# A change to a kernel

A Trainium2 kernel in raw Bass. Each change is traced through the code before it is run; then its result is given, and at the end why.

## The inputs

From the reference program:

~~~python
kernel_name = 'mk_vit_tower_d2_tok_img256_r4_281842'
~~~

The reference program's inputs, by name, type and shape:

~~~text
x: float32 [16, 64, 128, 64]
L0_tok_W: float32 [64, 1152]
L0_attn_qkv_w: float32 [192, 64]
L0_attn_qkv_b: float32 [192]
L0_attn_proj_w: float32 [64, 64]
L0_attn_proj_b: float32 [64]
L0_attn_bias_table: float32 [104]
L0_ffn_route_id: int32 [64]
L0_ffn_Wi: float32 [128, 64]
L0_ffn_bi: float32 [128]
L0_ffn_Wr: float32 [2, 16, 128, 128]
L0_ffn_br: float32 [2, 16, 128]
L0_ffn_Ws: float32 [2, 1, 128, 128]
L0_ffn_bs: float32 [2, 1, 128]
L0_ffn_Wo: float32 [64, 128]
L0_ffn_bo: float32 [64]
L1_attn_qkv_w: float32 [192, 64]
L1_attn_proj_w: float32 [64, 64]
L1_attn_proj_b: float32 [64]
L1_ffn_Wg: float32 [64, 8]
L1_ffn_bg: float32 [8]
L1_ffn_W1: float32 [8, 64, 128]
L1_ffn_b1: float32 [8, 128]
L1_ffn_W2: float32 [8, 128, 64]
L1_ffn_b2: float32 [8, 64]
~~~

## The kernel

This version passes the check below. Parts that the changes do not touch are left out, as marked.

~~~python
from contextlib import ExitStack
import concourse.bass as bass
from concourse import mybir
F32 = mybir.dt.float32
BF16 = mybir.dt.bfloat16
I32 = mybir.dt.int32
ALU = mybir.AluOpType
ACT = mybir.ActivationFunctionType
AX = mybir.AxisListType
B, C, T, V_LEN = 16, 64, 128, 64
N_TOK = 1024
P = 128
JT = N_TOK // P
H, HD = 8, 8
HID = 128
E = 8
G = 4
EPS = 1e-5
PARTS = 3
PROD = PARTS * PARTS * HD
WINDOW = 7
K_MAX = 96
K_NAT = 96
K_ALL = K_MAX + PARTS
UNITS = 16
PV_TILES = ((), (-4, -3, -2, -1), (), (), (), (0, 1, 2, 3), (), ())
HEAD_GROUPS = [(0, 1, 2), (3, 4, 5), (6, 7)]
UNIT = [(h, half) for hs in HEAD_GROUPS for half in (0, 1) for h in hs]
ACC_OF, ACC_FIRST, ACC_LAST = {}, set(), {}
# ... lines 30 to 36 left out
N_ACC = 6
ROWS_H = HD + 1
TILES = 8
RING_USES = TILES + 1
DMA_QK = (PARTS + 1) * PARTS * 16
SIDE_BANKS = {
# ... lines 43 to 46 left out
class Lin:
    def __init__(self, k, c):
        self.k, self.c = k, c
    def __add__(self, n):
        return Lin(self.k + n.k, self.c + n.c) if isinstance(n, Lin) else Lin(self.k, self.c + n)
    __radd__ = __add__
    def __sub__(self, n):
        return self + (-n)
    def __mul__(self, n):
        return Lin(self.k * n, self.c * n)
    __rmul__ = __mul__
def side_parts(stages):
    for name, b, *more in stages:
        n = 6 if name == "CR" else max(len(SIDE_BANKS.get(name, ())), 1)
        for k in range(n):
            yield (name, b, k, k == n - 1, *more)
def side_schedule(r, f1, f2, f3, first=False):
    at = {(s, t): [] for s in range(2 * UNITS) for t in range(TILES)}
    def put(s, t, name, b, *more, every=2):
        for k, part in enumerate(side_parts([(name, b, *more)])):
            n = TILES * s + t + every * k
            at[n // TILES, n % TILES].append(part)
    def middle_of(b, n):
        for dn, name, *more in ((0, "COMB"), (4, "CR"), (18, "PROJ", 0), (21, "LN1", "a"),
                                (26, "LN2", "a"), (27, "BO"), (35, "TR", "a"), (40, "H1"), (45, "L0"),
                                (51, "L1"), (57, "WO"), (60, "LN1", "1"), (66, "LN2", "1"),
                                (75, "TR", "1"), (81, "QK", 1), (87, "QV", 1)):
            put(0, n + dn, name, b, *more, every=3 if name == "COMB" else 2)
    if first:
        middle_of(r, 4)
        put(9, 0, "HO0", r + 1)
        put(12, 4, "SCR", r, 1)
        put(12, 3, "VC", r, 1, 0)
        put(13, 2, "RL", r, 1, 0)
    else:
        put(0, 2, "SCR", r, 1)
        put(0, 3, "VC", r, 1, 0)
        put(2, 0, "RL", r, 1, 0)
    if f2:
        put(0, 4, "LX", r + 2, 0)
    if f1:
        put(1, 0, "COMB", r - 1, every=3)
        put(1, 4, "CR", r - 1)
        put(3, 3, "PROJ", r - 1, 1)
        put(3, 4, "LN1", r - 1, "m")
        put(4, 1, "LN2", r - 1, "m")
        put(5, 1, "TR", r - 1, "m")
        put(5, 6, "GATE", r - 1)
        put(6, 0, "GT", r - 1)
        put(6, 5, "RANK", r - 1)
        put(7, 3, "MT", r - 1)
        for e in range(E):
# ... lines 99 to 102 left out
    if f2:
        put(3, 3, "TOKA", r + 2)
        put(4, 0, "LX", r + 2, 1)
        put(5, 5 if first else 4, "TOKB", r + 2)
        put(10 if first else 6, 3 if first else 4, "TOKC", r + 2)
        put(16, 2, "LN1", r + 2, "0")
        put(17, 2, "LN2", r + 2, "0")
# ... lines 110 to 113 left out
        put(21, 7, "SCR", r + 2, 0)
        put(23, 0, "RL", r + 2, 0, UNITS)
        put(29, 0, "HO0", r + 2)
    if f3:
# ... lines 118 to 121 left out
    for parts in at.values():
        banks = [SIDE_BANKS[x[0]][x[2]] for x in parts if x[0] in SIDE_BANKS]
        assert len(banks) == len(set(banks)), parts
    return at
def program_phases():
    start = [("TOKA", 0), ("LX", 0, 1), ("TOKB", 0), ("TOKC", 0), ("LN1", 0, "0"),
             ("LN2", 0, "0"), ("TR", 0, "0"), ("QK", 0, 0), ("QV", 0, 0), ("SCR", 0, 0),
             ("VC", 0, 0, 0), ("RL", 0, 0, 0), ("HO0", 0)]
    first = {(s, t): [] for s in range(UNITS) for t in range(TILES)}
    for s, *stages in ((0, ("LX", 1, 0)), (3, ("TOKA", 1), ("LX", 1, 1)), (5, ("TOKB", 1)),
# ... lines 132 to 134 left out
        for k, part in enumerate(side_parts(stages)):
            first[s, 2 * k].append(part)
    middle = [("VC", 1, 0, UNITS), ("RL", 1, 0, UNITS)]
    last = side_schedule(B - 1, True, False, False)
    tail = [x for s in range(UNITS, 2 * UNITS) for t in range(TILES) for x in last.pop((s, t))
            if x[0] != "HO1"]
    v_last = UNITS + 2 * UNITS * (B - 1)
    late = [("SCR", B - 1, 1), ("VC", B - 1, 1, v_last), ("RL", B - 1, 1, v_last)]
    for s in last:
        last[s] = [x for x in last[s] if x[0] not in ("SCR", "VC", "RL")]
    end = tail + list(side_parts([("HO1", B - 1)]))
    f1 = side_schedule(B, True, False, False)
    end += [x for s in sorted(f1) for x in f1[s] if x[0] not in ("SCR", "VC", "RL", "HO1")]
    r = Lin(1, 0)
    return [
        ("serial", None, 0, 0, list(side_parts(start))),
        ("units", (0, 0), 0, 0, first),
        ("serial", None, UNITS, 1, list(side_parts(middle))),
        ("pair", 0, UNITS, 1, side_schedule(0, False, True, True, True)),
        ("pair", 1, 3 * UNITS, 1, side_schedule(1, True, True, True)),
        ("loop", r, Lin(2 * UNITS, UNITS), 1, side_schedule(r, True, True, True)),
        ("pair", B - 2, UNITS + 2 * UNITS * (B - 2), 1, side_schedule(B - 2, True, False, True)),
        ("serial", None, v_last, 2, list(side_parts(late))),
        ("units", (1, B - 1), v_last, 2, last),
        ("serial", None, v_last + UNITS, 2, end),
    ]
LOOP_FROM, LOOP_TO = 2, B - 2
def side_counts(side, before):
    found, now = {}, dict(before)
    steps = side if isinstance(side, dict) else {(0, 0): side}
    for s in sorted(steps):
        for n, (name, _, k, is_last, *_) in enumerate(steps[s]):
            found[s, n] = dict(now)
            if is_last:
                now[name] = now.get(name, 0) + 1
            if name in SIDE_BANKS:
                bank = f"bank{SIDE_BANKS[name][k]}"
                now[bank] = now.get(bank, 0) + 1
    return found, now
NAMES = ["LX", "TOKA", "TOKB", "TOKC", "LN1", "LN2", "TR", "QK", "QV", "SCR", "VC", "RL", "HO0", "HO1",
# ... lines 175 to 189 left out
def unit_of(kind, it, s):
    if kind == "units":
        return it[0], it[1], s
    if s < UNITS:
        return 0, it + 1, s
    if s < 2 * UNITS:
        return 1, it, s - UNITS
    return 0, it + 2, s - 2 * UNITS
def tower_kernel(nc, x, w_dft, dft, const, onehot, qk_w, v_w, pw, qk_scale, wi, routed, shared, wo, bo,
                 table, route, wg, w1, b2, w2, out):
    with ExitStack() as ctx:
        def sb(name, shape, dt=F32):
            return ctx.enter_context(nc.sbuf_tensor(name, shape, dt))
        def bank(name):
            return ctx.enter_context(nc.psum_tensor(name, [P, 512], F32))
        def sem(name):
            return ctx.enter_context(nc.semaphore(name))
        QA = [sb(f"q_rows{a}", [K_ALL, H, N_TOK], BF16) for a in (0, 1)]
        KA = [sb(f"k_rows{a}", [K_ALL, H, N_TOK], BF16) for a in (0, 1)]
        VZ = [sb(f"v_padded{a}", [P, JT, H, 32]) for a in (0, 1)]
# ... lines 210 to 218 left out
        AB = sb("patch_halves", [P, N_TOK])
# ... lines 220 to 222 left out
        XT = sb("ln_rows", [P, N_TOK])
        QF = sb("qk_f32", [P, N_TOK])
        PT = sb("qk_parts", [P, PARTS, N_TOK], BF16)
        Vn = sb("v_natural", [P, JT, 64])
        rec = sb("reciprocals", [P, 512])
        OT = sb("attn_rows", [P, N_TOK])
        WC = sb("group_weights", [P, G, 2, HID + 1])
        WS = sb("shared_weights", [P, 2, HID + 1])
        HE = sb("hidden", [P, 2, N_TOK])
# ... lines 232 to 238 left out
        CT = sb("const", [P, n_const])
        ident, comb = CT[:, 0:P], [CT[:, P * (g + 1):P * (g + 2)] for g in range(3)]
        at = 4 * P
# ... lines 242 to 246 left out
        WQK = [sb(f"w_qk{a}", [P, P]) for a in (0, 1)]
        WV = [sb(f"w_v{a}", [P, 64]) for a in (0, 1)]
        WP = [sb(f"w_proj{a}", [P, 64]) for a in (0, 1)]
        scl = sb("qk_scale", [P, 1])
        WI = sb("w_in", [P, HID])
        WO = sb("w_out", [P, 64])
        bob = sb("b_out", [P, 64])
        WG = sb("w_gate", [P, E])
# ... lines 255 to 260 left out
        scr = [nc.dram_tensor(f"q_scratch{a}", (PARTS, 64, N_TOK), BF16, kind="Internal").ap()
               for a in (0, 1)]
        scr_k = [nc.dram_tensor(f"k_scratch{a}", (H, PARTS, HD, N_TOK), BF16, kind="Internal").ap()
                 for a in (0, 1)]
        NAT = [bank("nat0"), bank("nat1"), bank("nat2")]
        ST = [bank("st0"), bank("st1")]
        ACC = bank("acc")
        SIDE = [bank("side0"), bank("side1")]
        s_dft = sem("dft_in")
        s_dma, s_dve, s_pool, s_pe, s_act = (sem(n) for n in
                                             ("set_dma", "set_dve", "set_pool", "set_pe", "set_act"))
        nat_ready, nat_free, negm_ready = sem("nat_ready"), sem("nat_free"), sem("negm_ready")
        mchain, parts_ready, mrow_ready = sem("mchain"), sem("parts_ready"), sem("mrow_ready")
        maxrow_in = [sem("maxrow_in0"), sem("maxrow_in1")]
# ... lines 275 to 290 left out
        PHASES = counted_phases()
        block = ctx.enter_context(nc.Block())
        def counter(reg):
            def at(n):
                if isinstance(n, Lin):
                    if n.k:
                        assert n.k * LOOP_FROM + n.c > 0 and n.k > 0, (n.k, n.c)
                        return reg[0] * n.k + n.c
                    n = n.c
                return max(n, 0)
            return at
        def run_phases(eng, reg, body):
            for kind, it, v0, grp, side, found in PHASES:
                if kind == "loop":
                    with eng.Fori(LOOP_FROM, LOOP_TO) as r:
                        reg[0] = r
                        body("pair", it, v0, grp, side, found)
                else:
                    body(kind, it, v0, grp, side, found)
        def boundaries(kind, grp, v0, it):
            steps = UNITS if kind == "units" else 2 * UNITS
            starts = kind == "units" or it == 0 and not isinstance(it, Lin)
            ends = kind == "units" or (not isinstance(it, Lin) and it == B - 2)
            return steps, starts, ends
        def vc_index(a, b):
            if a == 1:
                return 2 * b + 3 if isinstance(b, Lin) or b < B - 1 else 2 * b + 2
            return 2 * b if isinstance(b, Lin) or b > 0 else 1
        N_SET_DMA = [0]
        SET_DVE, SET_POOL = 12, 10
        @block.sync
        def _(eng):
            reg = [None]
            at = counter(reg)
            def alone(_):
                eng.sem_inc(sp_passed, 1)
            n_dma = [0]
            def load(dst, src, done=s_dma):
                eng.dma_start(dst, src).then_inc(done, 16)
                n_dma[0] += 16 if done is s_dma else 0
            def load_x(b, half):
                item = x[b if isinstance(b, int) else reg[0] * b.k + b.c]
                for hh in range(2):
                    eng.dma_start(xt[64 * hh:64 * hh + 64, :, :],
                                  item.rearrange("c (m h j) v -> c m h (j v)", h=2, j=4)
                                  [:, 8 * half:8 * half + 8, hh]).then_inc(x_in, 16)
                if half == 0:
                    for hh in range(2):
                        eng.dma_start(xe[64 * hh:64 * hh + 64, :], item[:, T - 1, :]).then_inc(edge_in, 16)
# ... lines 340 to 372 left out
            def max_dma(kind, it, v0, s):
                a, b, u = unit_of(kind, it, s)
                h, half = UNIT[u]
                eng.dma_start(QA[a][K_MAX:K_ALL, h, half * 512:half * 512 + 512],
                              mrow[:, s % 2, :]).then_inc(maxrow_in[s % 2], 16)
            def side_stage(stage, n, v0):
                name, b, _, _, *more = stage
                if name == "LX":
                    half = more[0]
                    alone(eng.wait_ge(x_used, at(2 * b + half)))
                    load_x(b, half)
                elif name == "SCR":
                    a = more[0]
                    alone(eng.wait_ge(split_p, at(3 * (n["SCR"] + 1))))
                    alone(eng.wait_ge(qk_in[a], at(DMA_QK * b)))
                    eng.dma_start(scr[a].rearrange("i p n -> p i n"), PT[0:64, :, :]).then_inc(scr_out, 16)
                    for j in range(PARTS):
                        eng.dma_start(scr_k[a][:, j], PT[64:P, j, :]).then_inc(scr_out, 16)
                elif name == "RL":
                    a, at_unit = more
                    alone(eng.wait_ge(scr_out, at(16 * (1 + PARTS) * (n["RL"] + 1))))
                    alone(eng.wait_ge(st_ready, at(TILES * (v0 + at_unit))))
                    for i in range(PARTS):
                        rows = slice(PARTS * HD * i, PARTS * HD * (i + 1))
                        for j in range(PARTS):
                            row = PARTS * HD * i + HD * j
                            eng.dma_start(QA[a][row:row + HD, :, :],
                                          scr[a][i, 0:64, :].rearrange("(h d) n -> d h n", d=HD))\
                                .then_inc(qk_in[a], 16)
                        eng.dma_start(KA[a][rows, :, :],
                                      scr_k[a].rearrange("h j d n -> (j d) h n")).then_inc(qk_in[a], 16)
                elif name == "WCL":
                    alone(eng.wait_ge(hid_ready, at(6 * b)))
                    for g in range(G):
                        idx = b * G + g if isinstance(b, int) else reg[0] * (b.k * G) + (b.c * G + g)
                        e = eng.value_load(routes[0:1, bass.ds(idx, 1)], min_val=0, max_val=15)
                        eng.dma_start(WC[:, g, :, :], routed[bass.ds(e, 1)].squeeze(0)).then_inc(wc_in, 16)
                elif name == "OUT":
                    item = b if isinstance(b, int) else reg[0] * b.k + b.c
                    alone(eng.wait_ge(y_add, at(8 * (b + 1))))
                    eng.dma_start(out[item].rearrange("(p j) d -> p j d", j=JT), yacc[:, :, :])\
                        .then_inc(out_dma, 16)
            def body(kind, it, v0, grp, side, found):
                if kind == "serial":
                    for n, stage in enumerate(side):
                        side_stage(stage, found[(0, 0), n], v0 if stage[0] not in ("RL", "VC") else 0)
                    return
                steps, starts, ends = boundaries(kind, grp, v0, it)
# ... lines 421 to 433 left out
        def _(eng):
# ... lines 435 to 450 left out
            eng.wait_ge(s_dma, N_SET_DMA[1])
            def side_bank(n, k, use=0, passed=None):
                eng.wait_ge(side_free[k], at(n[f"bank{k}"] + use))
                if passed is not None:
                    eng.sem_inc(passed, 1)
                return SIDE[k]
            def tok_block(n, dst, cols, rhs):
                for j in range(4):
                    mm = eng.matmul(dst[:, 0:cols], Wf[:, j, :, :].rearrange("p a o -> p (a o)"), rhs(j),
                                    start=(j == 0), stop=(j == 3))
                return mm
            def side_stage(stage, n):
# ... lines 463 to 476 left out
                elif name == "TOKC":
                    eng.wait_ge(ab_ready, at(3 * (b + 1)))
                    bk = side_bank(n, 0)
                    for j in range(JT):
                        mm = eng.matmul(bk[:, j * 64:j * 64 + 64], AB[:, j * P:j * P + P], fold,
                                        start=(j == 0), stop=True, skip_group_check=True)
                    mm.then_inc(side_full[0], 1)
                elif name == "TR":
# ... lines 485 to 490 left out
                elif name == "QK":
# ... lines 492 to 494 left out
                    eng.matmul(bk[:, :], WQK[a][:, :], XT[:, k * 512:k * 512 + 512],
                               start=True, stop=True).then_inc(side_full[k], 1)
                elif name == "QV":
                    a = more[0]
                    bk = side_bank(n, 0)
                    for j in range(JT):
                        mm = eng.matmul(bk[:, j * 64:j * 64 + 64], XT[:, j * P:j * P + P], WV[a][:, :],
                                        start=(j == 0), stop=True, skip_group_check=True)
                    mm.then_inc(side_full[0], 1)
                elif name == "COMB":
# ... lines 505 to 512 left out
                elif name == "PROJ":
                    eng.wait_ge(tail_d, at(2 * (n["PROJ"] + 1)))
                    bk = side_bank(n, 0)
                    for j in range(JT):
                        mm = eng.matmul(bk[:, j * 64:j * 64 + 64], OT[:, j * P:j * P + P], WP[more[0]][:, :],
                                        start=(j == 0), stop=True, skip_group_check=True)
                    mm.then_inc(side_full[0], 1)
                elif name == "H1":
# ... lines 521 to 523 left out
                    for g in (2 * k, 2 * k + 1):
                        c = (g % 2) * 256
                        mm = eng.matmul(bk[:, c:c + 256], WI[:, :], xg[:, :, 32 * g:32 * g + 32],
                                        start=(g % 2 == 0), stop=True, skip_group_check=True)
                    mm.then_inc(side_full[k], 1)
                elif name in ("L0", "L1"):
# ... lines 530 to 533 left out
                    for g in (2 * k, 2 * k + 1):
                        c = (g % 2) * 256
                        mm = eng.matmul(bk[:, c:c + 256], WC[:, g, ll, 0:HID], HE[:, ll, g * 256:g * 256 + 256],
                                        start=(g % 2 == 0), stop=True, skip_group_check=True)
                    mm.then_inc(side_full[k], 1)
                elif name == "WO":
                    eng.wait_ge(hid_ready, at(6 * (b + 1)))
                    bk = side_bank(n, 0)
                    for j in range(JT):
                        mm = eng.matmul(bk[:, j * 64:j * 64 + 64], HE[:, 0, j * P:j * P + P], WO[:, :],
                                        start=(j == 0), stop=True, skip_group_check=True)
                    mm.then_inc(side_full[0], 1)
                elif name == "GATE":
                    eng.wait_ge(xt_ready, at(2 * n["TR"]))
                    bk = side_bank(n, 0)
                    for j in range(JT):
                        mm = eng.matmul(bk[:, j * E:j * E + E], XT[:, j * P:j * P + P], WG[:, :],
                                        start=(j == 0), stop=True, skip_group_check=True)
                    mm.then_inc(side_full[0], 1)
                elif name == "MT":
# ... lines 554 to 559 left out
                elif name.startswith("FE"):
                    e = int(name[2:])
                    if e == 0:
                        eng.wait_ge(mt_ready, at(2 * (b + 1)))
                    else:
                        eng.wait_ge(he_ready, at(16 * b + 2 * e))
                    bk = side_bank(n, 0)
                    for j in range(JT):
                        c = slice(j * P, j * P + P)
                        w, m = (B2[:, :], MTf[:, c]) if e == 0 else (W2[:, e - 1, :], HE[:, (e - 1) % 2, c])
                        mm = eng.matmul(bk[:, j * 64:j * 64 + 64], m, w, start=(j == 0), stop=True,
                                        skip_group_check=True)
                    mm.then_inc(side_full[0], 1)
                elif name.startswith("FW"):
                    e = int(name[2:])
                    bk = side_bank(n, k)
                    eng.matmul(bk[:, :], W1[:, e, :], XT[:, k * 512:k * 512 + 512],
                               start=True, stop=True).then_inc(side_full[k], 1)
            def parts_turn(idx, s, v):
                eng.wait_ge(nat_free, at(idx - len(NAT) + 1))
                eng.matmul(NAT[s[0]][0:4 * PARTS, 0:P], mpart[:, s[1], :, :].rearrange("p i q -> p (i q)"),
                           ident_b[:, :], start=True, stop=True).then_inc(nat_ready, 1)
            def turn_in(v0, grp, s, real, last=False):
                idx = RING_USES * v0 + (RING_USES * s + 2 * grp if not last else RING_USES * (s - 1) + 2 * grp + 1)
                place = (RING_USES * s + 2 * grp if not last else RING_USES * (s - 1) + 2 * grp + 1) % len(NAT)
                if real:
                    eng.wait_ge(parts_ready, at(v0 + s - 1))
                parts_turn(idx, (place, s % 2), None)
            def nat(kind, it, v0, grp, s, k):
                a, b, u = unit_of(kind, it, s)
                h, half = UNIT[u]
                if u == 0 and k == 0:
                    eng.wait_ge(qk_in[a], at(DMA_QK * (b + 1)))
                use = RING_USES * s + 2 * grp + 1 + k
                eng.wait_ge(nat_free, at(RING_USES * v0 + use - len(NAT) + 1))
                c, kh = half * 512 + (k // 2) * P, k % 2
                eng.matmul(NAT[use % len(NAT)][:, :], QA[a][0:K_NAT, h, c:c + P],
                           KA[a][0:K_NAT, h, kh * 512:kh * 512 + 512], start=True, stop=True)\
                    .then_inc(nat_ready, 1)
            def scores(kind, it, v0, s, t):
                a, b, u = unit_of(kind, it, s)
                h, half = UNIT[u]
                if t == 0:
                    if isinstance(v0, Lin):
                        units = Lin(v0.k // 2, v0.c // 2) + s // 2 + 1
                    else:
                        units = v0 // 2 + s // 2 + 1
                    eng.wait_ge(maxrow_in[s % 2], at(16 * units))
                eng.wait_ge(exp_done, at(TILES * (v0 + s) + t - 1))
                eng.matmul(ST[t % 2][:, :], KA[a][0:K_ALL, h, t * P:t * P + P],
                           QA[a][0:K_ALL, h, half * 512:half * 512 + 512], start=True, stop=True)\
                    .then_inc(st_ready, 1)
            def pv(a, b, u, v, si, t):
                h, half = UNIT[u]
                acc = ACC_OF[u]
                if u == 0 and t == 0:
                    eng.wait_ge(vc_done, at(vc_index(a, b)))
                eng.wait_ge(exp_done, at(TILES * v + t + 1))
                if u in ACC_FIRST and t == 0:
                    eng.wait_ge(acc_free, at(N_ACC * si + acc))
                c = 32 * (t % 4)
                mm = eng.matmul(ACC[c:c + 32, :], VZ[a][:, t, h, :], prob[:, t, :],
                                start=(u in ACC_FIRST and t < 4), stop=(u in ACC_LAST and t >= 4),
                                skip_group_check=True)
                mm.then_inc(pv_done, 1)
            def body(kind, it, v0, grp, side, found):
                if kind == "serial":
                    for n, stage in enumerate(side):
                        side_stage(stage, found[(0, 0), n])
                    return
                steps, starts, ends = boundaries(kind, grp, v0, it)
                si0 = Lin(v0.k // UNITS, v0.c // UNITS) if isinstance(v0, Lin) else v0 // UNITS
                if starts:
                    for s in range(3):
                        turn_in(v0, grp, s, s == 2)
                        for k in range(TILES):
                            nat(kind, it, v0, grp, s, k)
                def pv_at(s, t):
                    if s < 0:
                        if not starts:
                            pv(1, it - 1, UNITS - 1, v0 - 1, si0 - 1, t)
                        return
                    a, b, u = unit_of(kind, it, s)
                    pv(a, b, u, v0 + s, si0 + s // UNITS, t)
                for s in range(steps):
                    ahead = s + 3
                    has_nat = not (ends and ahead >= steps)
                    if not (ends and s + 1 >= steps):
                        turn_in(v0, grp, ahead, True, last=(ends and s + 2 == steps))
                    for t in range(TILES):
                        for n, stage in enumerate(side[s, t]):
                            side_stage(stage, found[(s, t), n])
                        if has_nat:
                            nat(kind, it, v0, grp, ahead, t)
                        scores(kind, it, v0, s, t)
                        for tile in PV_TILES[t]:
                            pv_at(s + tile // TILES, tile % TILES)
                if ends:
                    for t in range(PV_TILES[1][0] + TILES, TILES):
                        pv_at(steps - 1, t)
            run_phases(eng, reg, body)
        @block.scalar
        def _(eng):
            reg = [None]
            at = counter(reg)
            eng.wait_ge(s_dve, SET_DVE)
            eng.wait_ge(s_pool, SET_POOL)
            eng.wait_ge(s_dma, N_SET_DMA[1])
            def full(n, k, use=0):
                eng.wait_ge(side_full[k], at(n[f"bank{k}"] + use + 1))
                return SIDE[k]
            by_patch = AB[:, :].rearrange("p (j v n) -> p j v n", j=JT, n=2)
            def half_patches(bk, half):
                v = bk[:, :].rearrange("p (m v) -> p m v", m=8)
                eng.activation(by_patch[0:64, :, :, half], v[0:64], ACT.Copy)
                if half == 1:
                    eng.activation(by_patch[64:P, JT - 1, :, 0], v[64:P, 0, :], ACT.Copy)
                return eng.activation(by_patch[64:P, 0:JT - 1, :, half], v[64:P, 1:8, :], ACT.Copy)
            def side_stage(stage, n):
                name, b, k, is_last, *more = stage
                if name == "TOKA" and k == 0:
                    eng.wait_ge(h0n_ready, at(b))
                    bk = full(n, 1)
# ... lines 683 to 723 left out
                elif name in ("L0", "L1"):
# ... lines 725 to 728 left out
                    for g in (2 * k, 2 * k + 1):
                        c = (g % 2) * 256
                        dst = HE[:, 1, g * 256:g * 256 + 256].rearrange("p (j q) -> p j q", j=JT) \
                            if ll == 0 else \
                            HE[:, 0, :].rearrange("p (j g q) -> p j g q", j=JT, g=G)[:, :, g, :]
                        ins = eng.activation(dst, bk[:, c:c + 256].rearrange("p (j q) -> p j q", j=JT),
# ... lines 735 to 738 left out
                elif name == "MT":
# ... lines 740 to 744 left out
                    eng.sem_inc(mt_ready, 1)
                elif name.startswith("FW") and is_last:
                    e = int(name[2:])
                    eng.wait_ge(fe_t, at(8 * b + max(e - 1, 0)))
# ... lines 749 to 759 left out
            def acc_out(u, si):
                acc = ACC_LAST[u]
                if acc == 0:
                    eng.wait_ge(tail_d, at(2 * si))
                g, half = acc // 2, acc % 2
                eng.wait_ge(pv_done, at(TILES * (UNITS * si + u + 1)))
                eng.activation(acc_sb[:, g, half * 512:half * 512 + 512], ACC[:, :], ACT.Copy)\
                    .then_inc(acc_free, 1)
# ... lines 768 to 791 left out
        def _(eng):
# ... lines 793 to 795 left out
            def step(ins):
                ins.then_inc(s_dve, 1)
                done[0] += 1
                eng.wait_ge(s_dve, done[0])
# ... lines 800 to 832 left out
            eng.wait_ge(s_dma, N_SET_DMA[1])
            def full(n, k, use=0):
                eng.wait_ge(side_full[k], at(n[f"bank{k}"] + use + 1))
                return SIDE[k]
            def nat3(bk):
                return bk[:, :].rearrange("p (j c) -> p j c", j=JT)
            def side_stage(stage, n):
# ... lines 840 to 846 left out
                elif name == "LN1":
# ... lines 848 to 852 left out
                    elif more[0] == "1":
                        eng.wait_ge(h1n_ready, at(b + 1))
                    else:
                        eng.wait_ge(hres, at(n["PROJ"]))
                    eng.tensor_reduce(ln_s[:, 0, :], src[:, :, :], AX.X, ALU.add).then_inc(ln_d, 1)
# ... lines 858 to 860 left out
                elif name == "QV":
# ... lines 862 to 866 left out
                    eng.sem_inc(xt_used, 1)
                elif name == "CR" and k < 4:
                    c, before = k * P, 2 * n["CR"]
                    if k == 0:
# ... lines 871 to 890 left out
                elif name == "PROJ":
                    h, turn = (h0c, ho0) if more[0] == 0 else (h1c, ho1)
                    eng.wait_ge(turn, at(b + 1))
                    bk = full(n, 0)
# ... lines 895 to 920 left out
                elif name == "RANK":
# ... lines 922 to 925 left out
                    eng.wait_ge(fe_t, at(8 * b))
                    eng.tensor_scalar(mask[:, :, :], rank[:, :, :], 1.5, None, ALU.is_lt).then_inc(gate_d, 1)
                elif name.startswith("FE"):
                    e = int(name[2:])
                    bk = full(n, 0)
                    if e == 0:
                        eng.wait_ge(out_dma, at(16 * b))
                        eng.tensor_tensor(yacc[:, :, :], nat3(bk), h1c[:, :, :], ALU.add)\
                            .then_inc(side_free[0], 1)
                        eng.wait_ge(side_free[0], at(n["bank0"] + 1))
                        eng.sem_inc(y_init, 1)
                        return
                    eng.wait_ge(y_add, at(8 * b + max(e - 2, 0)))
                    eng.tensor_tensor(ytmp[:, (e - 1) % 2], nat3(bk),
                                      mask[:, :, e - 1:e].to_broadcast([P, JT, 64]), ALU.mult)\
                        .then_inc(side_free[0], 1)
                    eng.wait_ge(side_free[0], at(n["bank0"] + 1))
                    eng.sem_inc(fe_t, 1)
            def rows_out(v0, grp, s, dma_seen, last=False):
                idx = RING_USES * v0 + (RING_USES * s + 2 * grp if not last else RING_USES * (s - 1) + 2 * grp + 1)
                place = (RING_USES * s + 2 * grp if not last else RING_USES * (s - 1) + 2 * grp + 1) % len(NAT)
                half = Lin(v0.k // 2, v0.c // 2) if isinstance(v0, Lin) else v0 // 2
                eng.wait_ge(maxrow_in[s % 2], at(16 * (half + dma_seen)))
                eng.wait_ge(nat_ready, at(idx + 1))
                eng.tensor_copy(mrow[:, s % 2, :], NAT[place][0:4 * PARTS, 0:P]).then_inc(nat_free, 1)
                eng.wait_ge(nat_free, at(idx + 1))
                eng.sem_inc(mrow_ready, 1)
            def reduce_tile(v0, grp, s, k):
                use = RING_USES * s + 2 * grp + 1 + k
                eng.wait_ge(nat_ready, at(RING_USES * v0 + use + 1))
                if k == 0:
                    eng.wait_ge(negm_ready, at(v0 + s - 1))
                eng.tensor_reduce(mx[:, s % 2, k // 2, k % 2:k % 2 + 1], NAT[use % len(NAT)][:, :], AX.X, ALU.max)\
                    .then_inc(nat_free, 1)
            def unit_max(v0, grp, s):
                eng.wait_ge(nat_free, at(RING_USES * v0 + RING_USES * s + 2 * grp + 1 + TILES))
                eng.wait_ge(parts_ready, at(v0 + s - 1))
                eng.tensor_reduce(neg_max[:, s % 2, :], mx[:, s % 2, :, :], AX.X, ALU.max, negate=True)\
                    .then_inc(negm_ready, 1)
            def body(kind, it, v0, grp, side, found):
                if kind == "serial":
                    for n, stage in enumerate(side):
                        side_stage(stage, found[(0, 0), n])
                    return
                steps, starts, ends = boundaries(kind, grp, v0, it)
                if starts:
                    for s in range(3):
                        rows_out(v0, grp, s, 0)
                        for k in range(TILES):
                            reduce_tile(v0, grp, s, k)
                        unit_max(v0, grp, s)
                for s in range(steps):
                    ahead = s + 3
                    if not (ends and s + 1 >= steps):
                        rows_out(v0, grp, ahead, ahead // 2 - 1, last=(ends and s + 2 == steps))
                    for k in range(TILES):
                        when = divmod(TILES * s + k - 2, TILES)
                        if s > 0 or k >= 2:
                            for n, stage in enumerate(side[when]):
                                side_stage(stage, found[when, n])
                        if not (ends and ahead >= steps):
                            reduce_tile(v0, grp, ahead, k)
                    if not (ends and ahead >= steps):
                        unit_max(v0, grp, ahead)
                for when in ((steps - 1, TILES - 2), (steps - 1, TILES - 1)):
                    for n, stage in enumerate(side[when]):
                        side_stage(stage, found[when, n])
            run_phases(eng, reg, body)
        @block.gpsimd
        def _(eng):
            reg = [None]
            at = counter(reg)
            def alone(_):
                eng.sem_inc(pool_passed, 1)
            n_set = [0]
            def clear(ap, value=0.0):
                eng.memset(ap, value).then_inc(s_pool, 1)
                n_set[0] += 1
                eng.wait_ge(s_pool, n_set[0])
            clear(QA[1][64:K_ALL, :, :])
            clear(KA[1][64:K_MAX, :, :])
# ... lines 1007 to 1014 left out
            for a in (0, 1):
                for pos in range(3):
                    heads = [hs[pos] for hs in HEAD_GROUPS if pos < len(hs)]
                    c = ROWS_H * pos + HD
                    ins = eng.memset(VZ[a][:, :, heads[0]:heads[-1] + 1:3, c:c + 1], 1.0)
# ... lines 1020 to 1022 left out
            def wide(col):
                return ln_s[:, col, :].unsqueeze(2).to_broadcast([P, JT, 64])
            def side_stage(stage, n, v0):
                name, b, _, is_last, *more = stage
                if not is_last:
                    return
                if name == "LN1":
# ... lines 1030 to 1057 left out
                elif name == "VC":
# ... lines 1059 to 1062 left out
                    for pos in range(3):
                        heads = [hs[pos] for hs in HEAD_GROUPS if pos < len(hs)]
                        sl = slice(heads[0], heads[-1] + 1, 3)
                        c = ROWS_H * pos
# ... lines 1067 to 1084 left out
                    ins.then_inc(wc_ready, 1)
                elif name == "GATE":
                    for m, (tile, tri) in enumerate(((xc, low), (sq, upp))):
                        alone(eng.wait_ge(gate_d, at(5 * b + 2 + m)))
                        eng.tensor_tensor(tile[:, :, :], tile[:, :, :],
                                          tri.unsqueeze(1).to_broadcast([P, JT, 64]), ALU.mult)\
                            .then_inc(gate_p, 1)
                    alone(eng.wait_ge(gate_p, at(3 * b + 2)))
                    eng.tensor_tensor(xc[:, :, :], xc[:, :, :], sq[:, :, :], ALU.add).then_inc(gate_p, 1)
                elif name.startswith("FE") and name != "FE0":
                    e = int(name[2:]) - 1
                    alone(eng.wait_ge(fe_t, at(8 * b + e + 1)))
                    alone(eng.wait_ge(y_add, at(8 * b + e)))
                    alone(eng.wait_ge(y_init, at(b + 1)))
                    eng.tensor_tensor(yacc[:, :, :], yacc[:, :, :], ytmp[:, e % 2], ALU.add).then_inc(y_add, 1)
            def split_max(v0, grp, s):
                v = v0 + s
                alone(eng.wait_ge(negm_ready, at(v + 1)))
                alone(eng.wait_ge(nat_ready, at(RING_USES * v0 + RING_USES * s + 2 * grp + 1)))
                p, nm, rs = mpart[:, s % 2], neg_max[:, s % 2, :], mres[:, s % 2, :]
                eng.tensor_scalar(p[:, 0, :], nm, 1.0, 0.0, ALU.mult, ALU.add).then_inc(mchain, 1)
                alone(eng.wait_ge(mchain, at(3 * v + 1)))
                eng.tensor_tensor(rs, nm, p[:, 0, :], ALU.subtract).then_inc(mchain, 1)
                alone(eng.wait_ge(mchain, at(3 * v + 2)))
                eng.tensor_scalar(p[:, 1, :], rs, 1.0, 0.0, ALU.mult, ALU.add).then_inc(mchain, 1)
                alone(eng.wait_ge(mchain, at(3 * v + 3)))
                eng.tensor_tensor(p[:, 2, :], rs, p[:, 1, :], ALU.subtract).then_inc(parts_ready, 1)
            def body(kind, it, v0, grp, side, found):
                if kind == "serial":
                    for n, stage in enumerate(side):
                        side_stage(stage, found[(0, 0), n], 0)
                    return
                steps, starts, ends = boundaries(kind, grp, v0, it)
                if starts:
                    for s in range(3):
                        split_max(v0, grp, s)
                for s in range(steps):
                    for t in range(TILES):
                        for n, stage in enumerate(side[s, t]):
                            side_stage(stage, found[(s, t), n], v0)
                    if not (ends and s + 3 >= steps):
                        split_max(v0, grp, s + 3)
            run_phases(eng, reg, body)
def kernel(**inputs):
# ... lines 1129 to 1134 left out
    def rows(*parts, n=P):
        m = np.concatenate([np.asarray(p, f).reshape(-1, p.shape[-1]) for p in parts])
        return np.concatenate([m, np.zeros((n - m.shape[0], m.shape[1]), f)])
# ... lines 1138 to 1141 left out
    arrays["dft"] = np.concatenate([np.cos(ang), -np.sin(ang)]).astype(f) / f(4)
    tok = (np.arange(P)[None, :] * JT + np.arange(JT)[:, None]).ravel()
    hot = (tok[None, :] % WINDOW == np.arange(WINDOW)[:, None]).astype(f)
    arrays["onehot"] = np.concatenate([hot, hot])
    comb = np.zeros((3, P, P), f)
    for g, heads in enumerate(HEAD_GROUPS):
        for pos, h in enumerate(heads):
            for c in range(4):
                for d in range(HD):
                    comb[g, 32 * c + ROWS_H * pos + d, HD * h + d] = 1
                    comb[g, 32 * c + ROWS_H * pos + HD, 64 + HD * h + d] = 1
    e, o = np.arange(E)[:, None], np.arange(E)[None, :]
    low, upp = (o < e).astype(f).ravel(), (o > e).astype(f).ravel()
    eye = np.eye(P, dtype=f)
    arrays["const"] = np.concatenate(
        [eye, *comb, np.tile(low, (P, 1)), np.tile(upp, (P, 1)), eye[:, 0:64] + eye[:, 64:128],
         np.full((P, 8), -0.5, f)], axis=1)
    arrays["qk_scale"] = np.concatenate([np.full((64, 1), HD ** -0.5, f), np.ones((64, 1), f)])
    qkv, qkvb, qkv1 = inp["L0_attn_qkv_w"].T, inp["L0_attn_qkv_b"][None, :], inp["L1_attn_qkv_w"].T
    arrays["qk_w"] = np.stack([rows(qkv[:, 0:128], qkvb[:, 0:128]), rows(qkv1[:, 0:128])])
    arrays["v_w"] = np.stack([rows(qkv[:, 128:], qkvb[:, 128:]), rows(qkv1[:, 128:])])
    arrays["pw"] = np.stack([rows(inp[f"L{a}_attn_proj_w"].T, inp[f"L{a}_attn_proj_b"][None, :])
                             for a in (0, 1)])
    arrays["wi"] = rows(inp["L0_ffn_Wi"].T, inp["L0_ffn_bi"][None, :])
    wr = np.concatenate([inp["L0_ffn_Wr"].transpose(1, 3, 0, 2),
                         inp["L0_ffn_br"].transpose(1, 2, 0)[..., None]], axis=3)
    arrays["routed"] = wr
    arrays["shared"] = np.concatenate([inp["L0_ffn_Ws"][:, 0].transpose(2, 0, 1),
                                       inp["L0_ffn_bs"][:, 0].T[..., None]], axis=2)
    arrays["wo"] = inp["L0_ffn_Wo"].T
    arrays["bo"] = inp["L0_ffn_bo"]
    arrays["table"] = inp["L0_attn_bias_table"]
    arrays["route"] = inp["L0_ffn_route_id"]
    arrays["wg"] = rows(inp["L1_ffn_Wg"], inp["L1_ffn_bg"][None, :])
    w1 = np.concatenate([inp["L1_ffn_W1"].transpose(1, 0, 2), inp["L1_ffn_b1"][None]])
    arrays["w1"] = np.concatenate([w1, np.zeros((P - 65, E, HID), f)])
    arrays["b2"] = rows(inp["L1_ffn_b2"])
    arrays["w2"] = inp["L1_ffn_W2"].transpose(1, 0, 2)
    arrays = {k: np.ascontiguousarray(v) for k, v in arrays.items()}
    nc = _bacc.Bacc("TRN2", target_bir_lowering=False, num_devices=1)
    aps = {k: nc.dram_tensor(f"in_{k}", v.shape, _mybir.dt.from_np(v.dtype), kind="ExternalInput").ap()
           for k, v in arrays.items()}
    result = nc.dram_tensor("out_h", (B, N_TOK, 64), F32, kind="ExternalOutput").ap()
# ... lines 1185 to 1188 left out
~~~

## The check

Each version is built for the chip and then run in the instruction-level simulator with its race detector on. The run must end, and the outputs must be finite and agree with the reference within bounds. A version can fail by a data race, a semaphore race, a deadlock, NaN or inf, wrong values, a read of memory that it has not written, or a refusal by the build. The simulator fills memory that was never written with NaN and refuses most reads of bytes that still belong to an earlier tile.

## Change 1, to the kernel above

~~~diff
--- before.py
+++ after.py
@@ -77,7 +77,7 @@
         put(9, 0, "HO0", r + 1)
         put(12, 4, "SCR", r, 1)
         put(12, 3, "VC", r, 1, 0)
-        put(13, 2, "RL", r, 1, 0)
+        put(12, 6, "RL", r, 1, 0)
     else:
         put(0, 2, "SCR", r, 1)
         put(0, 3, "VC", r, 1, 0)
@@ -312,6 +312,12 @@
             starts = kind == "units" or it == 0 and not isinstance(it, Lin)
             ends = kind == "units" or (not isinstance(it, Lin) and it == B - 2)
             return steps, starts, ends
+        def nat_use(grp, s, k):
+            return RING_USES * s + 2 * grp + (1 if k is None else k + 1 if k else 0)
+        def turn_use(grp, s, steps, ends):
+            if ends and s >= steps:
+                return RING_USES * steps + 2 * grp + s - steps
+            return nat_use(grp, s, None)
         def vc_index(a, b):
             if a == 1:
                 return 2 * b + 3 if isinstance(b, Lin) or b < B - 1 else 2 * b + 2
@@ -579,18 +585,16 @@
                 eng.wait_ge(nat_free, at(idx - len(NAT) + 1))
                 eng.matmul(NAT[s[0]][0:4 * PARTS, 0:P], mpart[:, s[1], :, :].rearrange("p i q -> p (i q)"),
                            ident_b[:, :], start=True, stop=True).then_inc(nat_ready, 1)
-            def turn_in(v0, grp, s, real, last=False):
-                idx = RING_USES * v0 + (RING_USES * s + 2 * grp if not last else RING_USES * (s - 1) + 2 * grp + 1)
-                place = (RING_USES * s + 2 * grp if not last else RING_USES * (s - 1) + 2 * grp + 1) % len(NAT)
+            def turn_in(v0, s, use, real):
                 if real:
                     eng.wait_ge(parts_ready, at(v0 + s - 1))
-                parts_turn(idx, (place, s % 2), None)
+                parts_turn(RING_USES * v0 + use, (use % len(NAT), s % 2), None)
             def nat(kind, it, v0, grp, s, k):
                 a, b, u = unit_of(kind, it, s)
                 h, half = UNIT[u]
                 if u == 0 and k == 0:
                     eng.wait_ge(qk_in[a], at(DMA_QK * (b + 1)))
-                use = RING_USES * s + 2 * grp + 1 + k
+                use = nat_use(grp, s, k)
                 eng.wait_ge(nat_free, at(RING_USES * v0 + use - len(NAT) + 1))
                 c, kh = half * 512 + (k // 2) * P, k % 2
                 eng.matmul(NAT[use % len(NAT)][:, :], QA[a][0:K_NAT, h, c:c + P],
@@ -631,9 +635,10 @@
                 si0 = Lin(v0.k // UNITS, v0.c // UNITS) if isinstance(v0, Lin) else v0 // UNITS
                 if starts:
                     for s in range(3):
-                        turn_in(v0, grp, s, s == 2)
                         for k in range(TILES):
                             nat(kind, it, v0, grp, s, k)
+                            if k == 0:
+                                turn_in(v0, s, nat_use(grp, s, None), s == 2)
                 def pv_at(s, t):
                     if s < 0:
                         if not starts:
@@ -644,13 +649,13 @@
                 for s in range(steps):
                     ahead = s + 3
                     has_nat = not (ends and ahead >= steps)
-                    if not (ends and s + 1 >= steps):
-                        turn_in(v0, grp, ahead, True, last=(ends and s + 2 == steps))
                     for t in range(TILES):
                         for n, stage in enumerate(side[s, t]):
                             side_stage(stage, found[(s, t), n])
                         if has_nat:
                             nat(kind, it, v0, grp, ahead, t)
+                        if t == 0 and not (ends and s + 1 >= steps):
+                            turn_in(v0, ahead, turn_use(grp, ahead, steps, ends), True)
                         scores(kind, it, v0, s, t)
                         for tile in PV_TILES[t]:
                             pv_at(s + tile // TILES, tile % TILES)
@@ -941,9 +946,8 @@
                         .then_inc(side_free[0], 1)
                     eng.wait_ge(side_free[0], at(n["bank0"] + 1))
                     eng.sem_inc(fe_t, 1)
-            def rows_out(v0, grp, s, dma_seen, last=False):
-                idx = RING_USES * v0 + (RING_USES * s + 2 * grp if not last else RING_USES * (s - 1) + 2 * grp + 1)
-                place = (RING_USES * s + 2 * grp if not last else RING_USES * (s - 1) + 2 * grp + 1) % len(NAT)
+            def rows_out(v0, s, use, dma_seen):
+                idx, place = RING_USES * v0 + use, use % len(NAT)
                 half = Lin(v0.k // 2, v0.c // 2) if isinstance(v0, Lin) else v0 // 2
                 eng.wait_ge(maxrow_in[s % 2], at(16 * (half + dma_seen)))
                 eng.wait_ge(nat_ready, at(idx + 1))
@@ -951,7 +955,7 @@
                 eng.wait_ge(nat_free, at(idx + 1))
                 eng.sem_inc(mrow_ready, 1)
             def reduce_tile(v0, grp, s, k):
-                use = RING_USES * s + 2 * grp + 1 + k
+                use = nat_use(grp, s, k)
                 eng.wait_ge(nat_ready, at(RING_USES * v0 + use + 1))
                 if k == 0:
                     eng.wait_ge(negm_ready, at(v0 + s - 1))
@@ -970,14 +974,13 @@
                 steps, starts, ends = boundaries(kind, grp, v0, it)
                 if starts:
                     for s in range(3):
-                        rows_out(v0, grp, s, 0)
                         for k in range(TILES):
                             reduce_tile(v0, grp, s, k)
+                            if k == 0:
+                                rows_out(v0, s, nat_use(grp, s, None), 0)
                         unit_max(v0, grp, s)
                 for s in range(steps):
                     ahead = s + 3
-                    if not (ends and s + 1 >= steps):
-                        rows_out(v0, grp, ahead, ahead // 2 - 1, last=(ends and s + 2 == steps))
                     for k in range(TILES):
                         when = divmod(TILES * s + k - 2, TILES)
                         if s > 0 or k >= 2:
@@ -985,6 +988,8 @@
                                 side_stage(stage, found[when, n])
                         if not (ends and ahead >= steps):
                             reduce_tile(v0, grp, ahead, k)
+                        if k == 0 and not (ends and s + 1 >= steps):
+                            rows_out(v0, ahead, turn_use(grp, ahead, steps, ends), ahead // 2 - 1)
                     if not (ends and ahead >= steps):
                         unit_max(v0, grp, ahead)
                 for when in ((steps - 1, TILES - 2), (steps - 1, TILES - 1)):
@@ -1100,7 +1105,7 @@
             def split_max(v0, grp, s):
                 v = v0 + s
                 alone(eng.wait_ge(negm_ready, at(v + 1)))
-                alone(eng.wait_ge(nat_ready, at(RING_USES * v0 + RING_USES * s + 2 * grp + 1)))
+                alone(eng.wait_ge(nat_ready, at(RING_USES * v0 + nat_use(grp, s, None) + 1)))
                 p, nm, rs = mpart[:, s % 2], neg_max[:, s % 2, :], mres[:, s % 2, :]
                 eng.tensor_scalar(p[:, 0, :], nm, 1.0, 0.0, ALU.mult, ALU.add).then_inc(mchain, 1)
                 alone(eng.wait_ge(mchain, at(3 * v + 1)))
~~~

### Trace

1. The hunks, in order:
   - `side_schedule`: the first pair's `RL` for a=1 moves from (13,2) to (12,6). It touches `QA[1]`, `KA[1]`, `qk_in[1]`, `scr_out`.
   - New helpers `nat_use` and `turn_use`: indices into the `NAT` ring.
   - PE `turn_in` and `nat`: index taken from the helpers. Touches `nat_free`, `nat_ready`, `parts_ready`.
   - PE body: each turn now follows `nat(..., 0)`, in the opening and in the steps.
   - Vector `rows_out` and `reduce_tile`: same re-indexing. Touches `mrow`, `maxrow_in`, `mrow_ready`.
   - Vector body: `rows_out` now follows tile 0.
   - Pool `split_max`: the `nat_ready` threshold follows the new turn index.

2. The index expression `(1 if k is None else k + 1 if k else 0)` gives k=0 → 0, None → 1, k=1 → 2, k=7 → 8. These are nine distinct uses 0..8, matching `RING_USES` = 9. PE issues nat 0, turn, nat 1..7, and Vector frees in the same order. Could 0 be confused with None? `k is None` is tested first, so 0 falls to the last arm.

3. Ring ends. With `units` v0=0, grp=0, steps=16, the real units cover uses 0..143. The guard `not (ends and s + 1 >= steps)` allows s=13 (ahead 16) and s=14 (ahead 17). `turn_use` gives 144+0 and 144+1. No nat exists there, since `ahead >= steps`. The pair at v0=16, grp=1 begins at 144+2=146, which is contiguous. In the last pair, steps=32, ahead 32 and 33 give 288+2 and 288+3 over its v0. The next group has grp=2, so base +4 over 9·v_last, again contiguous. In a pair that does not end, ahead=32 gives 9·32+2, the next pair's first use plus one for the turn. That agrees with `nat_use` at its s=0.

4. PSUM slots. 9·v0 is divisible by 3, so `use % 3` agrees with the absolute index. The turn at absolute idx waits for `nat_free >= idx - 2`, so uses 0..idx-3 are free, and idx-3 is the former holder of the bank. Trip s=1 of the opening: turn idx 10, bank 1, needs 8 frees, covering use 7 in bank 1. Middle, unit 5: nat 0 idx 45 bank 0 needs 43 frees, covering use 42 in bank 0. Last turn 145, bank 1, needs 143, covering use 142 in bank 1. Two engines in one bank and quadrant at once would be a collision under the Trainium skill's PSUM page; these waits exclude it.

5. Vector reads. `reduce_tile` waits for `nat_ready` at its use+1 and `rows_out` at idx+1, with PE incrementing on the matmuls themselves, which the TensorE page states complete in program order. `rows_out` then waits `nat_free >= idx+1`, which its own copy meets as the (idx+1)th free; tile 0's free is idx. `unit_max` waits for `9s + 2*grp + 1 + TILES`, the count after all nine uses, so every `mx` cell has landed.

6. Does `mpart` keep its order? `turn_in` for unit s reads `mpart[:, s % 2]` after `parts_ready >= v0+s-1`, meaning unit s-2 is split. Pool then overwrites that half for unit s once `nat_ready` reaches turn index+1. For s=4 the turn is idx 37 and the wait is 38. The old threshold would have been 37 and would have let Pool write during the transpose read; the changed line covers it. The unreal opening turns read the half before Pool's `split_max(0)` and `split_max(1)`. At a later start those bytes belong to v0-2 and v0-1, whose `parts_ready` PE already awaited at the closing turns. The first start's initial contents rest on left-out setup lines, and their reader sees the same bytes as before.

7. `mrow`: `rows_out(ahead)` still waits for `maxrow_in[ahead % 2]` at half + ahead//2 - 1. At pair s=1, ahead=4, that asks one DMA beyond the earlier groups, unit 0's, which last used slot 0. The opening has s=0,1,2 with 0. The counts of `mrow_ready` per step do not change.

8. Can the new PE order deadlock? In step s PE does side(s,0), nat 0, turn, `scores(s,0)`. Scores need the rows of unit s, made by turn(s+2) in step s-1, or by the opening turn 2 for unit 0. Nat 1 (idx base+2) needs the preceding unit's use 8 free. Nat 2 (base+3) needs use 0 free and nat 3 (base+4) needs the turn's use free; Vector reaches both after reading nat 0 and the turn, already issued.

9. Side stages versus the turn. Vector at k=0 runs side (s-1,6), then reduce 0, then `rows_out`. If PE side(s,0) needed Vector side (s-1,7), Vector would stand at `reduce_tile(ahead, 0)`, or where there is no nat at `rows_out`, waiting for a nat or turn behind it. In the steps with a nat the old order had the same dependency through `reduce_tile(ahead, 0)`, whose nat also followed side(s,0), so no new cycle is formed there. Vector side (s-1,6) now precedes `rows_out`, but its PE producer precedes the turn too.

10. The new danger is `qk_in`. Nat for u=0, k=0 waits `qk_in[a] >= DMA_QK*(b+1)` and now stands before the turn. In the first pair that nat is ahead=16, step 13. Were `RL` still at (13,2) on the sync queue, a `max_dma` placed earlier in step 13 could need the step-13 turn, closing a cycle. At (12,6) the sync engine passes `RL` before any step-13 work. A `max_dma` of step 12 needs at most the step-12 turn, already issued. The exact place of `max_dma` in the sync body is left out.

11. Is (12,6) too early for its data? `SCR` r,1 is at (12,4), so `n["RL"]` and `scr_out >= 64*(n["RL"]+1)` still follow it on the same queue. `SCR` waits for `split_p`, fed by `QK`: `middle_of(r, 4)` puts it at 85 and 87, steps (10,5) and (10,7), before step 13's nat. `st_ready >= 8*v0` = 128 is met by the opening units. The destination `QA[1]`, `KA[1]` has no earlier attention reader. The Trainium skill's DMA page says a dependent DMA needs the full completion count; the `scr_out` wait supplies it.

12. The other reloads: (2,0) precedes step 13 in later pairs; (23,0) with `st_ready` 8·(v0+16) needs scores only through step 15 and precedes step 29; the serial reloads precede their `units` or `pair` phase. None waits for a turn behind the blocked nat.

13. Weighing. Indices, bank ownership, the Pool threshold and the tail turns all agree. The riskiest new access is the turn queued behind the `qk_in` wait, closed by `put(12, 6, "RL", r, 1, 0)`; next is Pool's overwrite of `mpart`, closed by the `nat_use(grp, s, None) + 1` wait. What remains is the unseen sync body. The forecast is a pass.

Verdict before the run: it passes the check (chance of passing: 88 in 100).

### Result

The version passed the check.

## Why change 1 passed

A near version deadlocked:

~~~text
DeadlockException: Deadlock detected!
simulate(): machine quiescent with 5 timeline(s) still parked — deadlock:
  Core 0: PE waits for SP, SP waits for DVE, DVE waits for PE.
  The program has branches, so an instruction said to be still to come may never run.
  Core 0: PE is stuck at I-3295 (EventSemaphore, just before kernel.py:600): qk_in1 (Sem140) is 0 and must be >= 192. SP I-386 (DMACopy, kernel.py:405) would add 16, but comes 4 instructions after I-380, where SP is stuck; 59 more instructions would add to it.
[cut]
~~~

From that version to this one:

~~~diff
--- before.py
+++ after.py
@@ -78,5 +78,5 @@
         put(12, 4, "SCR", r, 1)
         put(12, 3, "VC", r, 1, 0)
-        put(13, 2, "RL", r, 1, 0)
+        put(12, 6, "RL", r, 1, 0)
     else:
         put(0, 2, "SCR", r, 1)
~~~

The place most likely to break is the first use of `QA[1]`. PE now issues `nat(..., 0)` before the turn, and for u=0 that nat waits `qk_in[a] >= DMA_QK * (b + 1)`. DMA_QK is (3+1)·3·16 = 192. In the first pair, unit 16 is a=1, b=0, reached as `ahead` in step 13. Its turn supplies the row block for unit 14, whose `max_dma` is the sync queue's work around that step.

The near version kept `put(13, 2, "RL", r, 1, 0)`. Its run shows PE at `qk_in1`, 0 where 192 is needed. SP is stuck at I-380, before I-386, which would add 16. SP waits for DVE and DVE for PE. The likely links are SP waiting for `mrow_ready` and DVE waiting in `reduce_tile` or `rows_out` for `nat_ready`; the message names neither, and the sync body is left out.

`put(12, 6, "RL", r, 1, 0)` places the twelve reload DMAs ahead of step 13's row transfer, so the count reaches 12·16 = 192 without the blocked turn. It still follows `SCR` at (12,4), and `scr_out` holds it until the scratch has landed. The deciding rule comes from the code, and the message confirms it: on an in-order queue, the producer of a wait must not stand behind work that needs what follows that wait. Execution on a chip is not run.

The trace in hindsight. The forecast was right. Step 10 decided it: it named the `qk_in` wait before the turn, the reload at (13,2), and the cycle through the row transfer, and the near version's message shows that same ring of PE, SP and DVE. Step 11 adds the check that the earlier slot still has its data. Step 6 is false in one point, which step 13 repeats: the old threshold of 37 would not have let Pool write during the transpose read. `split_max` first waits for `negm_ready >= v+1`, and `unit_max` raises that only after `nat_free` has counted all nine uses of the unit, the turn's copy included. The changed `nat_ready` line keeps the index consistent but does not close that hazard. Step 10 rested on the left-out sync body for the place of `max_dma`, and step 6 left the first contents of `mpart` to setup lines. The result settles for the simulator that the reload at (12,6) is early enough and that no unwritten `mpart` bytes are read.

To carry over. When a matmul with a load wait is moved ahead of a transpose on the same in-order queue, check on the loading queue that no transfer needing that transpose stands before the load, above all at the first use of each buffer.
